# A change to a kernel

A Trainium2 kernel in raw Bass. Each change is traced through the code before it is run; then its result is given, and at the end why.

## The inputs

The reference program's inputs, by name, type and shape:

~~~text
L0_attn_a_hidden_states: float32 [2, 512, 256]
L0_attn_a_x_proj_w: float32 [48, 256]
L0_attn_a_dt_proj_w: float32 [256, 16]
L0_attn_a_dt_proj_b: float32 [256]
L0_attn_a_A_log: float32 [256, 16]
L0_attn_a_D: float32 [256]
L0_attn_b_gamma: float32 [256]
L0_attn_b_Wq: float32 [256, 2048]
L0_attn_b_Wkv: float32 [256, 256]
L0_attn_b_Wo: float32 [2048, 256]
L0_ffn_gate_w: float32 [16, 256]
L0_ffn_Wg: float32 [16, 256, 128]
L0_ffn_Wu: float32 [16, 256, 128]
L0_ffn_Wd: float32 [16, 128, 256]
L0_ffn_sWg: float32 [256, 256]
L0_ffn_sWu: float32 [256, 256]
L0_ffn_sWd: float32 [256, 256]
L1_attn_a_Wq: float32 [2048, 256]
L1_attn_a_Wk: float32 [512, 256]
L1_attn_a_Wv: float32 [512, 256]
L1_attn_a_Wo: float32 [256, 2048]
L1_attn_b_wq: float32 [256, 2048]
L1_attn_b_wk: float32 [256, 2048]
L1_attn_b_wv: float32 [256, 2048]
L1_attn_b_wo: float32 [2048, 256]
L1_ffn_gate_w: float32 [64, 256]
L1_ffn_w_gate: float32 [64, 256, 176]
L1_ffn_w_up: float32 [64, 256, 176]
L1_ffn_w_down: float32 [64, 176, 256]
L1_ffn_sw_gate: float32 [256, 352]
L1_ffn_sw_up: float32 [256, 352]
L1_ffn_sw_down: float32 [352, 256]
~~~

## The kernel

This version passes the check below. Parts that the changes do not touch are left out, as marked.

~~~python
from contextlib import ExitStack
import concourse.bass as bass
from concourse import mybir
F32 = mybir.dt.float32
BF16 = mybir.dt.bfloat16
F32R = mybir.dt.float32r
ALU = mybir.AluOpType
ACT = mybir.ActivationFunctionType
AX = mybir.AxisListType
P = 128
T, H = 1024, 256
SEQ = 512
NSEQ = T // SEQ
NT, NC = T // P, H // P
EPS = 1e-5
HEADS = 16
# ... lines 17 to 24 left out
GE = P // CAP
# ... lines 26 to 29 left out
    def __init__(self, nc, name, prime=0):
        self.sem = nc.alloc_semaphore(f"{name}_{nc.next_id()}")
        self.prime = prime
def sbuf(nc, name, shape, dtype):
    return nc.sbuf_tensor(f"{name}_{nc.next_id()}", shape, dtype)
def psum(nc, name, shape, dtype):
    return nc.psum_tensor(f"{name}_{nc.next_id()}", shape, dtype)
def wait(eng, count, n, i=0, per=0):
    if isinstance(i, int):
        n += i * per
        if n > 0:
            eng.wait_ge(count.sem, n + count.prime)
    else:
        assert n + count.prime > 0, (count.sem, n)
        eng.wait_ge(count.sem, i * per + (n + count.prime))
# ... lines 45 to 47 left out
def layer_norm(nc, g, gamma=None, again=False, split=False):
    rounds = 2 if again else 1
    stats, moved, rooted, normed, turned, kept_v, kept_a, high = counts = [
# ... lines 51 to 58 left out
    ):
        @block.vector
        def _(dve):
            for r in range(rounds):
# ... lines 63 to 73 left out
                for t in range(NT):
                    dve.tensor_scalar(g.xn[:, t, :], src[:, t, :], mv[:, t, 0:1], rstd[:, t:t + 1],
                                      ALU.subtract, ALU.mult).then_inc(normed.sem, 1)
            for c in range(NC):
                dve.wait_ge(turned.sem, c * NT + NT // 2)
# ... lines 79 to 84 left out
            for j in range(NC * NSEQ if split else 0):
                dve.wait_ge(high.sem, j + 1)
                c, cut = j // NSEQ, slice(j % NSEQ * SEQ, (j % NSEQ + 1) * SEQ)
                dve.tensor_tensor(g.xl[:, c, cut], g.xt[:, c, cut], g.xh[:, c, cut].bitcast(F32), ALU.subtract)
        @block.scalar
        def _(act):
# ... lines 91 to 93 left out
            for c in range(NC):
                act.wait_ge(turned.sem, (c + 1) * NT)
# ... lines 96 to 101 left out
                for s in range(NSEQ if split else 0):
                    act.wait_ge((kept_v, kept_a)[s].sem, c + 1)
                    cut = slice(s * SEQ, (s + 1) * SEQ)
                    act.activation(g.xh[:, c, cut], g.xt[:, c, cut], ACT.Copy).then_inc(high.sem, 1)
        @block.tensor
        def _(pe):
            for c in range(NC):
                for t in range(NT):
                    pe.wait_ge(normed.sem, NT * (rounds - 1) + t + 1)
                    pe.transpose(turn[:, c, t * P:(t + 1) * P], g.xn[:, t, c * P:(c + 1) * P],
                                 g.ident[:, :]).then_inc(turned.sem, 1)
    finish(nc, counts)
def selective_scan(nc, g, d):
# ... lines 115 to 140 left out
    ):
# ... lines 142 to 146 left out
        def _(sp):
            sp.dma_start(xw[:, :, :], d["xw"]).then_inc(c["loaded"].sem, 16)
            sp.dma_start(dtw[:, :], d["dtw"]).then_inc(c["loaded"].sem, 16)
            sp.dma_start(vecs[:, :], d["vecs"]).then_inc(c["loaded"].sem, 16)
            sp.dma_start(pick1[:, :], d["pick"]).then_inc(c["loaded"].sem, 16)
        @block.gpsimd
        def _(pool):
# ... lines 154 to 156 left out
            pool.sem_inc(c["read"].sem, c["read"].prime)
# ... lines 158 to 165 left out
        def _(pe):
# ... lines 167 to 181 left out
            pe.sem_inc(c["summed"].sem, c["summed"].prime)
            pe.wait_ge(c["split"].sem, 1)
# ... lines 184 to 204 left out
            for t in range(NT):
# ... lines 206 to 210 left out
                last.then_inc(c["turned"].sem, 1)
        @block.scalar
        def _(act):
            for s in range(NSEQ):
                act.wait_ge(c["projected"].sem, s + 1)
                act.activation(rows[:, s * SEQ:(s + 1) * SEQ], acc[0:XROWS, 0, s * SEQ:(s + 1) * SEQ],
                               ACT.Copy).then_inc(c["rows"].sem, 1)
# ... lines 218 to 230 left out
            act.sem_inc(c["copied"].sem, c["copied"].prime)
            with act.Fori(0, N_STATE // 2) as i:
                for k in range(2):
# ... lines 234 to 237 left out
                    for which, to in enumerate((bs, cs)):
# ... lines 239 to 243 left out
                        act.activation(to[:, k, :], wide[:, which, :], ACT.Copy).then_inc(c["copied"].sem, 1)
        @block.vector
        def _(dve):
# ... lines 247 to 259 left out
            dve.tensor_copy(stack[2 * HALF:A3, :], rest[2 * HALF:A3, :]).then_inc(c["split"].sem, 1)
# ... lines 261 to 270 left out
            dve.tensor_tensor(du[:, :, :], delta[:, :, :], g.xt[:, :, :], ALU.mult).then_inc(c["ready"].sem, 1)
            dve.wait_ge(c["ready"].sem, 1)
            dve.sem_inc(c["state"].sem, c["state"].prime)
            with dve.Fori(0, N_STATE // 2) as i:
                for k in range(2):
                    wait(dve, c["decay"], 2 * (k + 1), i, 4)
                    dve.memset(decay[:, k, :, 0:T:SEQ], 0.0).then_inc(c["zeroed"].sem, 1)
# ... lines 278 to 283 left out
                    for dc in range(NC):
                        wait(dve, c["driven"], 2 * k + dc + 1, i, 4)
                        wait(dve, c["read"], 2 * k + dc - 3, i, 4)
                        dve.tensor_tensor_scan(state[:, k, dc, :], decay[:, k, dc, :], drive[:, k, dc, :], 0.0,
                                               ALU.mult, ALU.add).then_inc(c["state"].sem, 1)
            for dc in range(NC):
                wait(dve, c["summed"], 2 * N_STATE - NC + dc + 1)
                wait(dve, c["read"], 2 * N_STATE)
                for s in range(NSEQ):
                    cut = slice(s * SEQ, (s + 1) * SEQ)
                    dve.scalar_tensor_tensor(state[:, 0, dc, cut], g.xt[:, dc, cut], dvec[:, dc:dc + 1],
                                             acc[:, dc, cut], ALU.mult, ALU.add).then_inc(c["gated"].sem, 1)
            for t in range(0, NT, 2):
                dve.wait_ge(c["turned"].sem, t + 2)
# ... lines 298 to 300 left out
def mixture(nc, g, d):
# ... lines 302 to 329 left out
    ):
        @block.sync
        def _(sp):
            sp.dma_start(router[:, :, :], d["router0"]).then_inc(c["loaded"].sem, 16)
            with sp.Fori(0, NU0 // 2) as i:
                for k in range(2):
                    src = d["w0"][bass.ds(2 * i + k, 1)].rearrange("o p n -> p (o n)")
                    wait(sp, c["gu_low"], k - 1, i, 2)
                    sp.dma_start(gu[:, k, :], src[:, 0:GU]).then_inc(gu_full[k].sem, 16)
                    wait(sp, c["d_low"], k - 1, i, 2)
                    sp.dma_start(wd[:, k, :], src[:, GU:]).then_inc(d_full[k].sem, 16)
        @block.tensor
        def _(pe):
            pe.sem_inc(c["down"].sem, c["down"].prime)
            pe.sem_inc(c["inner"].sem, c["inner"].prime)
# ... lines 345 to 350 left out
            def gate_up(i, n):
                k = n % 2
                wait(pe, c["gu_low"], n + 1, i, 2)
                for s in range(NSEQ):
                    wait(pe, c["prod"], 2 * n - 1 + s, i, 4)
                    cut = slice(s * SEQ, (s + 1) * SEQ)
# ... lines 357 to 364 left out
            def down(i, n):
                k = n % 2
                wait(pe, c["d_low"], n + 1, i, 2)
                for t in range(NT):
# ... lines 369 to 372 left out
                    cut = slice(t * P, (t + 1) * P)
# ... lines 374 to 388 left out
        def _(act):
            for n in ("silu", "high", "gu_high", "d_high"):
                act.sem_inc(c[n].sem, c[n].prime)
            def split_gu(i, n):
                wait(act, gu_full[n % 2], 16 * (n // 2) + 16, i, 16)
                wait(act, c["inner"], 2 * n - 2, i, 4)
                act.activation(gu_hi[:, n % 2, :], gu[:, n % 2, :], ACT.Copy).then_inc(c["gu_high"].sem, 1)
            def split_d(i, n):
                wait(act, d_full[n % 2], 16 * (n // 2) + 16, i, 16)
                wait(act, c["down"], 2 * n - 2, i, 4)
                act.activation(wd_hi[:, n % 2, :], wd[:, n % 2, :], ACT.Copy).then_inc(c["d_high"].sem, 1)
# ... lines 400 to 424 left out
        def _(pool):
            pool.sem_inc(c["gu_low"].sem, c["gu_low"].prime)
            pool.sem_inc(c["d_low"].sem, c["d_low"].prime)
            def split_gu(i, n):
                wait(pool, c["gu_high"], n + 1, i, 2)
                pool.tensor_tensor(gu_lo[:, n % 2, :], gu[:, n % 2, :], gu_hi[:, n % 2, :].bitcast(F32),
                                   ALU.subtract).then_inc(c["gu_low"].sem, 1)
            def split_d(i, n):
                wait(pool, c["d_high"], n + 1, i, 2)
                pool.tensor_tensor(wd_lo[:, n % 2, :], wd[:, n % 2, :], wd_hi[:, n % 2, :].bitcast(F32),
                                   ALU.subtract).then_inc(c["d_low"].sem, 1)
# ... lines 436 to 444 left out
        def _(dve):
            for n in ("prod", "low", "added"):
                dve.sem_inc(c[n].sem, c[n].prime)
# ... lines 448 to 453 left out
            def inner_low(i, n, s):
                wait(dve, c["high"], 2 * n + s + 1, i, 4)
                cut = slice(s * SEQ, (s + 1) * SEQ)
                dve.tensor_tensor(inner_lo[:, n % 2, cut], inner[:, s, :], inner_hi[:, n % 2, cut].bitcast(F32),
                                  ALU.subtract).then_inc(c["low"].sem, 1)
# ... lines 459 to 484 left out
            link(dve.scalar_tensor_tensor(left[:, :, :], left[:, :, :], 0.0, score[:, :, :], ALU.is_lt, ALU.mult))
# ... lines 486 to 488 left out
            link(dve.tensor_scalar(total[:, :], total[:, :], ROUTED_SCALE, None, ALU.mult))
            link(dve.tensor_tensor(weight[:, :, 0:NE0], left[:, :, :],
                                   total[:, :].unsqueeze(2).broadcast_to([P, NT, NE0]), ALU.mult))
# ... lines 492 to 508 left out
def attention(nc, g, d, name, kv_every, window):
    UNITS = HEADS * NSEQ
    U = 4 if kv_every == 4 else 2
    BODY = U * NSEQ
    LOOPS = HEADS // U - 1
    KVSLOTS = 2 if kv_every == 1 else 1
    NQ = SEQ // P
    groups = [[0, 1], [2, 3]] if window else [[0, 1], [2], [3]]
    NG = len(groups)
    keys = [list(range(max(0, t - 1) if window else 0, t + 1)) for t in range(NQ)]
    cols, psum_col, width = [], [], []
    for gr in groups:
        at = 0
        for t in gr:
            cols.append(sum(len(keys[s]) for s in range(t)) * P)
            psum_col.append(at)
            at += len(keys[t]) * P
        width.append(at)
    WIDTH = sum(width)
    def has_kv(m):
        return (m // NSEQ) % kv_every == 0
    def before(m, kind):
        if m < 0 and kv_every < HEADS:
            return before(m + BODY, kind) - before(BODY, kind)
        if m < 0:
            return m + NSEQ if kind == "rope" else NSEQ
        kv = sum(has_kv(j) for j in range(m))
        return kv if kind == "v" else m + kv
    per_rope = BODY if kv_every == HEADS else before(BODY, "rope")
# ... lines 538 to 574 stand in the diff
            return c["pt_" + mover[gi]], n * len(own) + own.index(gi) + 1, BODY * len(own)
        @block.sync
        def _(sp):
            sp.dma_start(ropes[:, 0], d["rope_q"]).then_inc(c["loaded"].sem, 16)
            sp.dma_start(ropes[:, 1], d["rope_k"]).then_inc(c["loaded"].sem, 16)
# ... lines 580 to 586 stand in the diff
                    kvh = h // kv_every
                    at = bass.ds(i * (U // kv_every) + kvh, 1)
                    wait(sp, c["vproj"], NSEQ * (kvh + 1 - KVSLOTS), i, per_v)
                    sp.dma_start(wkv[:, kvh % KVSLOTS].rearrange("p a c n -> p (a c) n"),
                                 d[name + "_kv"][at].rearrange("o p a c n -> p (o a c) n")) \
                        .then_inc(kv_full[kvh % KVSLOTS].sem, 16)
            if kv_every == HEADS:
                sp.dma_start(wkv[:, 0].rearrange("p a c n -> p (a c) n"),
                             d[name + "_kv"][0:1].rearrange("o p a c n -> p (o a c) n")).then_inc(kv_full[0].sem, 16)
            with sp.Fori(0, HEADS // U) as i:
                for h in range(U):
                    load(i, h)
            sp.dma_start(wo[:, :, :], d[name + "_o"]).then_inc(c["wo"].sem, 16)
        @block.tensor
        def _(pe):
            for n in ("proj", "vproj", "scores", "turned", "values"):
                pe.sem_inc(c[n].sem, c[n].prime)
            pe.wait_ge(c["ready"].sem, 1)
            def rope_unit(i, m, which):
                s = m % NSEQ
                r = before(m, "rope") + which
# ... lines 608 to 622 stand in the diff
                kvh = m // NSEQ // kv_every
                wait(pe, kv_full[kvh % KVSLOTS], 16 * (kvh // KVSLOTS) + 16, i, 16 * (U // kv_every) // KVSLOTS)
                wait(pe, c["vkept"], before(m, "v"), i, per_v)
                if not VBANK:
                    wait(pe, c["okept"], m - 1, i, BODY)
                for t in range(NQ):
                    for kc in range(NC):
                        last = pe.matmul(v_bank[:, t * P:(t + 1) * P],
                                         g.xt[:, kc, s * SEQ + t * P:s * SEQ + (t + 1) * P],
                                         wkv[:, kvh % KVSLOTS, 1, kc, :], start=(kc == 0), stop=(kc == NC - 1))
                last.then_inc(c["vproj"].sem, 1)
            def score(i, m, gi):
                s = m % NSEQ
                if gi == 0:
                    r = before(m + 1, "rope") if m >= 0 else 0
                    wait(pe, c["rotated"], r, i, per_rope)
                wait(pe, c["expd"], NG * (m - 1) + gi + 1, i, NG * BODY)
                for t in groups[gi]:
                    out = s_bank[gi][:, psum_col[t]:psum_col[t] + len(keys[t]) * P]
                    pe.matmul(out, q[:, s, t * P:(t + 1) * P],
                              k[:, s, keys[t][0] * P:(keys[t][-1] + 1) * P], start=True, stop=False)
                    lo = 0 if window and len(keys[t]) == 2 else 1
                    last = pe.matmul(out[:, (len(keys[t]) - 2 + lo) * P:], g.identb[:, :],
                                     mask[:, lo:, :].rearrange("p a n -> p (a n)"), start=False, stop=True)
                last.then_inc(c["scores"].sem, 1)
            def turn(i, n, gi):
                s = n % NSEQ
                wait(pe, c["normed"], NG * n + gi + 1, i, NG * BODY)
                j = NG * n + gi - 2
                cnt, at, per = turned_by(j // NG, j % NG)
                wait(pe, cnt, at, i, per)
# ... lines 654 to 661 stand in the diff
                s = n % NSEQ
                for e in ("v", "a"):
                    own = [j for j in range(NG) if mover[j] == e]
                    wait(pe, c["pt_" + e], (n + 1) * len(own), i, BODY * len(own))
                wait(pe, c["okept"], n, i, BODY)
                wait(pe, c["vkept"], before(n + 1, "v"), i, per_v)
                if not VBANK:
                    m = min(n + 2, UNITS - i * BODY) if isinstance(i, int) else n + 2
                    wait(pe, c["vkept"], before(m, "v"), i, per_v)
                order = [0, 2, 1, 3] if window else list(range(NQ))
                for j, x in enumerate(order):
                    to = min(x + 2, NQ) * P if window else SEQ
                    last = pe.matmul(o_bank[:, x * P:to], v[:, s, x, :], pt[:, s, x, x * P:to],
                                     start=(j == 0), stop=(j == NQ - 1))
                last.then_inc(c["values"].sem, 1)
            def slot(i, n):
                static = isinstance(i, int)
                live = lambda m: not static or 0 <= i * BODY + m < UNITS
                kv = lambda m: has_kv(m) and (kv_every < HEADS or static and i * BODY + m < NSEQ)
                for gi in range(NG):
                    if live(n + 1):
                        score(i, n + 1, gi)
                    if live(n):
                        turn(i, n, gi)
                if live(n + 3):
# ... lines 687 to 689 left out
                if live(n):
                    sum_values(i, n)
                if live(n + 2) and kv(n + 2):
# ... lines 693 to 700 left out
            pe.wait_ge(c["wo"].sem, 16)
            wait(pe, c["okept"], UNITS)
            for t in range(NT):
                for h in range(HEADS):
                    last = pe.matmul(banks[:, t // 2, (t % 2) * H:(t % 2 + 1) * H], o[:, h, t * P:(t + 1) * P],
                                     wo[:, h, :], start=(h == 0), stop=(h == HEADS - 1))
                last.then_inc(c["out"].sem, 1)
        def move_turned(eng, i, n, gi):
            s = n % NSEQ
            wait(eng, c["turned"], NG * n + gi + 1, i, NG * BODY)
            wait(eng, c["values"], n - 1, i, BODY)
            at = 0
            for t in groups[gi]:
                m = len(keys[t])
                src = t_bank[(NG * n + gi) % 2][:, at:at + m * P].rearrange("p (k q) -> p k q", q=P)
                dst = pt[:, s, keys[t][0]:keys[t][-1] + 1, t * P:(t + 1) * P]
                if mover[gi] == "v":
                    last = eng.tensor_copy(dst, src)
                else:
                    last = eng.activation(dst, src, ACT.Copy)
                at += m * P
# ... lines 722 to 729 stand in the diff
                wait(act, c["rotated"], r - 1, i, per_rope)
                act.activation(swap[0:P // 2, r % 2, :], p_bank[r % 2][P // 2:P, :], ACT.Copy)
                act.activation(swap[P // 2:P, r % 2, :], p_bank[r % 2][0:P // 2, :], ACT.Copy) \
                    .then_inc(c["swapped"].sem, 1)
            def exps(i, m, gi):
                s = m % NSEQ
                wait(act, c["peak"], NG * m + gi + 1, i, NG * BODY)
                wait(act, c["turned"], NG * (m - 2) + gi + 1, i, NG * BODY)
                for t in groups[gi]:
                    n = len(keys[t]) * P
                    last = act.activation(prob[:, s, cols[t]:cols[t] + n], s_bank[gi][:, psum_col[t]:psum_col[t] + n],
                                          ACT.Exp, bias=peak[:, s, t:t + 1], accum_out=sums[:, s, t:t + 1])
                last.then_inc(c["expd"].sem, 1)
            def slot(i, n):
                static = isinstance(i, int)
                live = lambda m: not static or 0 <= i * BODY + m < UNITS
                kv = lambda m: has_kv(m) and (kv_every < HEADS or static and i * BODY + m < NSEQ)
                for gi in range(NG):
                    if gi == NG - 1 and live(n):
                        move_turned(act, i, n, NG - 1)
                    if live(n + 1):
                        exps(i, n + 1, gi)
                if live(n + 3):
                    swap_halves(i, n + 3, 0)
                    if kv(n + 3):
                        swap_halves(i, n + 3, 1)
                if live(n):
                    wait(act, c["values"], n + 1, i, BODY)
                    h = n // NSEQ
                    s = n % NSEQ
                    at = bass.ds(i * U + h, 1) if not static else slice(i * U + h, i * U + h + 1)
                    act.activation(o[:, at, s * SEQ:(s + 1) * SEQ].rearrange("p a n -> p (a n)"), o_bank,
                                   ACT.Copy).then_inc(c["okept"].sem, 1)
                if live(n + 2) and kv(n + 2):
                    m = n + 2
                    wait(act, c["vproj"], before(m, "v") + 1, i, per_v)
# ... lines 766 to 771 stand in the diff
                for n in range(BODY):
                    slot(i, n)
            for n in range(BODY):
                slot(LOOPS, n)
        @block.vector
        def _(dve):
            dve.wait_ge(c["loaded"].sem, 48)
            dve.tensor_scalar(mask[:, :, :], mask1[:, :, :], NEG, None, ALU.mult) \
                .then_inc(c["ready"].sem, 1)
            for n in ("cosed", "sined", "pt_v"):
                dve.sem_inc(c[n].sem, c[n].prime)
            def peaks(i, m, gi):
                s = m % NSEQ
                wait(dve, c["scores"], NG * m + gi + 1, i, NG * BODY)
                wait(dve, c["expd"], NG * (m - 2) + gi + 1, i, NG * BODY)
                for t in groups[gi]:
                    last = dve.reduce_max(peak[:, s, t:t + 1],
                                          s_bank[gi][:, psum_col[t]:psum_col[t] + len(keys[t]) * P],
                                          axis=AX.X, negate=True)
                last.then_inc(c["peak"].sem, 1)
            def recips(i, m, gi):
                s = m % NSEQ
                wait(dve, c["expd"], NG * m + gi + 1, i, NG * BODY)
                cut = slice(groups[gi][0], groups[gi][-1] + 1)
                dve.reciprocal(recip[:, s, cut], sums[:, s, cut]).then_inc(c["recip"].sem, 1)
            def rotate(i, m, which):
                r = before(m, "rope") + which
                wait(dve, c["swapped"], r + 1, i, per_rope)
                wait(dve, c["rotated"], r - 1, i, per_rope)
                dve.tensor_tensor(cosed[:, r % 2, :], p_bank[r % 2], ropes[:, which, 0, :], ALU.mult) \
                    .then_inc(c["cosed"].sem, 1)
                dve.tensor_tensor(swap[:, r % 2, :], swap[:, r % 2, :], ropes[:, which, 1, :], ALU.mult) \
                    .then_inc(c["sined"].sem, 1)
            def slot(i, n):
                static = isinstance(i, int)
                live = lambda m: not static or 0 <= i * BODY + m < UNITS
                kv = lambda m: has_kv(m) and (kv_every < HEADS or static and i * BODY + m < NSEQ)
                for gi in range(NG):
                    if live(n + 1):
# ... lines 811 to 813 left out
                    if live(n) and mover[gi] == "v":
                        move_turned(dve, i, n, gi)
                if live(n + 1):
                    recips(i, n + 1, NG - 1)
                if live(n + 3):
                    rotate(i, n + 3, 0)
                    if kv(n + 3):
                        rotate(i, n + 3, 1)
            for n in range(-3, 0):
                slot(0, n)
            with dve.Fori(0, LOOPS) as i:
                for n in range(BODY):
                    slot(i, n)
            for n in range(BODY):
                slot(LOOPS, n)
            for t in range(0, NT, 2):
                dve.wait_ge(c["out"].sem, t + 2)
                x2 = g.x[:, t:t + 2, :].rearrange("p a h -> p (a h)")
# ... lines 832 to 845 stand in the diff
                r = before(m, "rope") + which
                wait(pool, c["sined"], r + 1, i, per_rope)
                wait(pool, c["cosed"], r + 1, i, per_rope)
                wait(pool, c["scores"], NG * (m - 1), i, NG * BODY)
                pool.tensor_tensor((k if which else q)[:, s, :], cosed[:, r % 2, :], swap[:, r % 2, :], ALU.add) \
                    .then_inc(c["rotated"].sem, 1)
            def slot(i, n):
                static = isinstance(i, int)
                live = lambda m: not static or 0 <= i * BODY + m < UNITS
                kv = lambda m: has_kv(m) and (kv_every < HEADS or static and i * BODY + m < NSEQ)
                if live(n + 1):
                    for gi in range(NG):
                        norms(i, n + 1, gi)
                if live(n + 3):
# ... lines 860 to 865 stand in the diff
                for n in range(BODY):
                    slot(i, n)
            for n in range(BODY):
                slot(LOOPS, n)
    finish(nc, c.values())
def capacity_mixture(nc, g, d):
    c = {n: Count(nc, n, p) for n, p in (
        ("loaded", 0), ("own_v", 0), ("logits", 0), ("shared_w", 0), ("peak", 0), ("expd", 0), ("masked", 0),
        ("places", 0), ("sparts", 0), ("routed", 0), ("sinner", 0), ("ssilu", 0), ("sprod", 0), ("based", 0),
        ("gu_even", 0), ("gu_odd", 0), ("d_even", 0), ("d_odd", 0),
        ("picked", 4), ("gathered", 4), ("buffered", 4), ("sloted", 4), ("spread0", 4), ("spread1", 4),
        ("kept0", 4), ("kept1", 4), ("inner", 4), ("silu", 4), ("acted", 4), ("turned", 4), ("moved", 4),
        ("down", 4), ("split", 4), ("summed", 4), ("chain", 0), ("parted", 0))}
    gu_full, d_full = (c["gu_even"], c["gu_odd"]), (c["d_even"], c["d_odd"])
    SENTINEL = 2.0
    BODY = 2
    LOOPS = NG1 // BODY - 1
    with ExitStack() as ctx:
        def sb(name, shape, dtype):
            return ctx.enter_context(sbuf(nc, name, shape, dtype))
        router = sb("router", [P, NC, NE1], F32)
        ranks1 = sb("ranks", [P, 2 * P], F32)
        ranks = sb("ranks_b", [P, 2 * P], BF16)
        slot1 = sb("slot1", [P, CAP], F32)
        own = sb("own", [P, GE * 3], F32)
        peak = sb("peak", [P, NT], F32)
        sums = sb("sums", [P, NT], F32)
        score = sb("score", [P, NT, NE1 + 2], F32)
        left = sb("left", [P, NT, NE1 + 2], F32)
        top = sb("top", [P, NT, 8], F32)
        maskb = sb("maskb", [P, NT, NE1], BF16)
        prior = sb("prior", [P, NT, NE1], BF16)
        place = sb("place", [P, NT, NE1], F32)
        wrest = sb("wrest", [P, NT, NE1], F32)
        wpart = sb("wpart", [P, NT, NE1], BF16)
        wparts = sb("wparts", [P, NT, NE1, 3], BF16)
        xrest = sb("xrest", [P, NT, H], F32)
        xparts = sb("xparts", [P, 3, NT, H], BF16)
        shgu = sb("shgu", [P, 2, NC, 2 * FF1], F32)
        shd = sb("shd", [HF1, NSH, H], F32)
        shsilu = sb("shsilu", [HF1, 2, SEQ], F32)
        shinner = sb("shinner", [HF1, NSH, T], F32)
        wgu = sb("wgu", [P, 2, GE, NC, 2 * FF1], F32)
        wd = sb("wd", [HF1, 2, GE, 2, H], F32)
        pick = sb("pick", [P, 2, NT, P], BF16)
        pickt = sb("pickt", [P, 2, T], BF16)
        buf = sb("buf", [P, 2, NC, P], F32)
        wtmp = sb("wtmp", [P, 2, GE * 3], F32)
        wslot = sb("wslot", [P, 2], F32)
        silu = sb("silu", [P, FF1], F32)
        acted = sb("acted", [P, FF1], F32)
        actt = sb("actt", [HF1, 2, P], F32)
        y = sb("y", [P, H], F32)
        yrest = sb("yrest", [P, H], F32)
        yparts = sb("yparts", [P, 2, 3, H], BF16)
        acc = ctx.enter_context(psum(nc, "acc", [P, NT, H], F32))
        banks = ctx.enter_context(psum(nc, "banks", [P, 4, SEQ], F32))
        block = ctx.enter_context(nc.Block())
        b_gather, b_weight = banks[:, 0, 0:NC * P], banks[:, 0, NC * P:NC * P + GE * 3]
        b_spread, b_inner = banks[:, 1, :], banks[:, 2, 0:2 * FF1]
# ... lines 926 to 929 left out
        def _(sp):
            for to, name in ((router[:, :, :], "router1"), (ranks1[:, :], "before"), (slot1[:, :], "slot1"),
                             (own[:, :], "own")):
                sp.dma_start(to, d[name]).then_inc(c["loaded"].sem, 16)
            sp.dma_start(shgu[:, :, :, :], d["shared1_gu"].rearrange("p a c n -> p a c n")).then_inc(c["shared_w"].sem, 16)
            sp.dma_start(shd[:, :, :], d["shared1_d"]).then_inc(c["shared_w"].sem, 16)
            with sp.Fori(0, NG1 // BODY) as i:
                for k in range(BODY):
                    at = bass.ds(BODY * i + k, 1)
                    wait(sp, c["inner"], k - 1, i, BODY)
                    sp.dma_start(wgu[:, k], d["w1_gu"][at].rearrange("o p e c n -> p (o e) c n")) \
                        .then_inc(gu_full[k].sem, 16)
                    wait(sp, c["down"], k - 1, i, BODY)
                    sp.dma_start(wd[:, k], d["w1_d"][at].rearrange("o p e c n -> p (o e) c n")) \
                        .then_inc(d_full[k].sem, 16)
        def live(i, m):
            return not isinstance(i, int) or 0 <= i * BODY + m < NG1
        @block.tensor
        def _(pe):
            for n in ("inner", "down", "gathered", "spread0", "spread1", "turned", "summed"):
                pe.sem_inc(c[n].sem, c[n].prime)
# ... lines 951 to 982 left out
            def gather(i, m):
# ... lines 984 to 993 left out
                at = bass.ds(BODY * i + m, 1) if not isinstance(i, int) else slice(BODY * i + m, BODY * i + m + 1)
# ... lines 995 to 1017 left out
            def turn(i, n):
                wait(pe, c["acted"], n + 1, i, BODY)
                wait(pe, c["split"], n, i, BODY)
                for j in range(2):
                    last = pe.transpose(b_turn[:, j * P:(j + 1) * P], acted[:, j * HF1:(j + 1) * HF1], g.ident[:, :])
                last.then_inc(c["turned"].sem, 1)
# ... lines 1024 to 1033 left out
            def sum_up(i, n):
                k = n % 2
                wait(pe, c["split"], n + 1, i, BODY)
# ... lines 1037 to 1067 left out
        def _(act):
            for n in ("buffered", "silu", "moved", "kept1"):
                act.sem_inc(c[n].sem, c[n].prime)
            act.wait_ge(c["peak"].sem, 1)
# ... lines 1072 to 1074 left out
            last.then_inc(c["expd"].sem, 1)
# ... lines 1076 to 1079 left out
            def slot(i, n):
# ... lines 1081 to 1086 left out
                if live(i, n):
# ... lines 1088 to 1090 left out
                    wait(act, c["turned"], n + 1, i, BODY)
# ... lines 1092 to 1094 left out
                if live(i, n + 1):
# ... lines 1096 to 1098 left out
                    act.activation(pickt[:, m % 2, SEQ:T], b_spread, ACT.Copy).then_inc(c["kept1"].sem, 1)
# ... lines 1100 to 1108 left out
        def _(dve):
            for n in ("picked", "sloted", "kept0", "acted", "split"):
                dve.sem_inc(c[n].sem, c[n].prime)
# ... lines 1112 to 1121 left out
            dve.reduce_max(peak[:, :], banks[:, 0, :].rearrange("p (t e) -> p t e", t=NT), axis=AX.X, negate=True) \
                .then_inc(c["peak"].sem, 1)
            dve.wait_ge(c["expd"].sem, 1)
# ... lines 1125 to 1142 left out
            def shared_product(n):
                j, s = n // NSEQ, n % NSEQ
                dve.wait_ge(c["ssilu"].sem, n + 1)
                dve.tensor_tensor(shinner[:, j, s * SEQ:(s + 1) * SEQ], shsilu[:, n % 2, :],
                                  b_sh[0:HF1, (n % 2) * 2 + 1, :], ALU.mult).then_inc(c["sprod"].sem, 1)
# ... lines 1148 to 1170 left out
            dve.sem_inc(c["parted"].sem, 1)
            def picks(i, m):
                wait(dve, c["spread1"], m - 1, i, BODY)
                at = bass.ds((BODY * i + m) * GE, GE) if not isinstance(i, int) \
# ... lines 1175 to 1180 left out
            def slot(i, n):
                if live(i, n + 1):
# ... lines 1183 to 1185 left out
                    wait(dve, c["split"], m - 1, i, BODY)
# ... lines 1187 to 1189 left out
                if live(i, n):
                    wait(dve, c["silu"], n + 1, i, BODY)
                    wait(dve, c["turned"], n, i, BODY)
# ... lines 1193 to 1201 left out
                if live(i, n):
# ... lines 1203 to 1206 left out
                    at = 4 * n if isinstance(i, int) else 4 * n
                    dve.tensor_scalar(y[:, :], b_out, wslot[:, k:k + 1], None, ALU.mult).then_inc(c["chain"].sem, 1)
                    wait(dve, c["chain"], at + 1, i, 4 * BODY)
                    dve.tensor_copy(yparts[:, k, 0, :], y[:, :]).then_inc(c["chain"].sem, 1)
                    wait(dve, c["chain"], at + 2, i, 4 * BODY)
                    dve.tensor_tensor(y[:, :], y[:, :], yparts[:, k, 0, :], ALU.subtract).then_inc(c["chain"].sem, 1)
                    wait(dve, c["chain"], at + 3, i, 4 * BODY)
                    dve.tensor_copy(yparts[:, k, 1, :], y[:, :]).then_inc(c["chain"].sem, 1)
                    wait(dve, c["chain"], at + 4, i, 4 * BODY)
                    dve.tensor_tensor(yparts[:, k, 2, :], y[:, :], yparts[:, k, 1, :], ALU.subtract) \
                        .then_inc(c["split"].sem, 1)
# ... lines 1218 to 1233 left out
def hybrid_layers_kernel(nc, ins, out):
    g = Shared()
    with (
        nc.sbuf_tensor("x", [P, NT, H], F32) as g.x,
        nc.sbuf_tensor("xn", [P, NT, H], F32) as g.xn,
        nc.sbuf_tensor("xt", [P, NC, T], F32) as g.xt,
        nc.sbuf_tensor("xh", [P, NC, T], F32R) as g.xh,
        nc.sbuf_tensor("xl", [P, NC, T], F32R) as g.xl,
        nc.sbuf_tensor("ident", [P, P], F32) as g.ident,
# ... lines 1243 to 1246 left out
        nc.sbuf_tensor("gamma", [P, NC], F32) as g.gamma,
    ):
        loaded, = counts = [Count(nc, "loaded")]
        with nc.Block() as block:
            @block.sync
            def _(sp):
                sp.dma_start(g.x[:, :, :], ins["x"]).then_inc(loaded.sem, 16)
                sp.dma_start(g.ident[:, :], ins["ident"]).then_inc(loaded.sem, 16)
                sp.dma_start(g.gamma[:, :], ins["gamma"]).then_inc(loaded.sem, 16)
                sp.wait_ge(loaded.sem, 48)
            @block.vector
            def _(dve):
                dve.memset(g.zeros[:, :], 0.0)
                dve.memset(g.eps[:, :], EPS)
                dve.memset(g.one[:, :], 1.0)
                dve.wait_ge(loaded.sem, 48)
                dve.tensor_copy(g.identb[:, :], g.ident[:, :])
        finish(nc, counts)
        stages(nc, g, ins)
        stored, = counts = [Count(nc, "stored")]
        with nc.Block() as block:
            @block.sync
            def _(sp):
                sp.dma_start(out, g.x[:, :, :]).then_inc(stored.sem, 16)
                sp.wait_ge(stored.sem, 16)
def stages(nc, g, ins):
    layer_norm(nc, g)
# ... lines 1274 to 1288 stand in the diff
def kernel(**inputs):
    import numpy as np
    import concourse.bacc as bacc
    from concourse.bass_utils import run_bass_kernel_spmd
    a = {k: np.asarray(v) for k, v in inputs.items()}
    def chunks(w):
        w = w.reshape(*w.shape[:-2], -1, P, w.shape[-1])
        return np.moveaxis(w, -3, -2)
    def heads(w):
        return np.moveaxis(chunks(w).reshape(P, NC, -1, P), 2, 0)
    def tokens(x):
        return x.reshape(NT, P, H).transpose(1, 0, 2)
    arrays = {}
    arrays["x"] = tokens(a["L0_attn_a_hidden_states"].reshape(T, H))
    arrays["ident"] = np.eye(P, dtype=np.float32)
    arrays["gamma"] = a["L0_attn_b_gamma"].reshape(NC, P).T
    w = a["L0_attn_a_x_proj_w"].T
    bc, dt = w[:, DT_RANK:], w[:, :DT_RANK]
    arrays["xw"] = chunks(np.concatenate([bc, bc, bc, dt], 1))
    dtw = np.zeros((XROWS, H), np.float32)
    dtw[XROWS - DT_RANK:] = a["L0_attn_a_dt_proj_w"].T
    arrays["dtw"] = dtw
    arrays["vecs"] = np.concatenate([
        a["L0_attn_a_dt_proj_b"].reshape(NC, P).T, a["L0_attn_a_D"].reshape(NC, P).T,
        a["L0_attn_a_A_log"].reshape(NC, P, N_STATE).transpose(1, 0, 2).reshape(P, -1)], 1)
    arrays["pick"] = np.tile(np.eye(2 * N_STATE, dtype=np.float32), (3, 1))
    gate, up, down = (a["L0_ffn_" + n] for n in ("Wg", "Wu", "Wd"))
    sgate, sup, sdown = (a["L0_ffn_s" + n] for n in ("Wg", "Wu", "Wd"))
    gate = np.concatenate([gate, sgate.reshape(H, 2, FF0).transpose(1, 0, 2)])
    up = np.concatenate([up, sup.reshape(H, 2, FF0).transpose(1, 0, 2)])
    down = np.concatenate([down, sdown.reshape(2, FF0, H)])
    arrays["w0"] = np.concatenate([chunks(gate).reshape(NU0, P, -1), chunks(up).reshape(NU0, P, -1), down], 2)
    arrays["router0"] = chunks(a["L0_ffn_gate_w"].T)
    inv = 1.0 / np.float32(10000.0) ** (np.arange(0, P, 2, dtype=np.float32) / np.float32(P))
    angle = np.arange(SEQ, dtype=np.float32)[None, :] * inv.astype(np.float32)[:, None]
    cos, sin = np.cos(angle), np.sin(angle)
    rope = np.stack([np.concatenate([cos, cos]), np.concatenate([-sin, sin])], 1)
    arrays["rope_k"] = rope
    arrays["rope_q"] = rope * np.float32(P ** -0.5)
    q, k = np.arange(P)[:, None], np.arange(P)[None, :]
    arrays["mask"] = np.concatenate([np.where(k > q, 0, 1), np.where(k > q, 1, 0)], 1).astype(np.float32)
    pairs = np.concatenate([np.arange(0, P, 2), np.arange(1, P, 2)])
    def unpaired(w):
        return w.T.reshape(H, -1, P)[:, :, pairs].reshape(H, -1)
    kv = a["L0_attn_b_Wkv"]
    weights = {
        "mqa": (a["L0_attn_b_Wq"], kv[:, :P], kv[:, P:], a["L0_attn_b_Wo"]),
        "gqa": (unpaired(a["L1_attn_a_Wq"]), unpaired(a["L1_attn_a_Wk"]), a["L1_attn_a_Wv"].T, a["L1_attn_a_Wo"].T),
        "mha": tuple(a["L1_attn_b_" + n] for n in ("wq", "wk", "wv", "wo")),
    }
    for n, (wq, wk, wv, wo) in weights.items():
        arrays[n + "_q"] = heads(wq)
        arrays[n + "_kv"] = np.stack([heads(wk), heads(wv)], 2)
        arrays[n + "_o"] = wo.reshape(HEADS, P, H).transpose(1, 0, 2)
    gu = chunks(np.concatenate([a["L1_ffn_w_gate"], a["L1_ffn_w_up"]], 2))
    arrays["w1_gu"] = gu.reshape(NG1, GE, P, NC, 2 * FF1).transpose(0, 2, 1, 3, 4)
    arrays["w1_d"] = a["L1_ffn_w_down"].reshape(NG1, GE, 2, HF1, H).transpose(0, 3, 1, 2, 4)
    arrays["shared1_gu"] = np.stack([chunks(a["L1_ffn_sw_gate"]), chunks(a["L1_ffn_sw_up"])], 1)
    arrays["shared1_d"] = a["L1_ffn_sw_down"].reshape(NSH, HF1, H).transpose(1, 0, 2)
# ... lines 1348 to 1364 left out
~~~

## The check

Each version is built for the chip and then run in the instruction-level simulator with its race detector on. The run must end, and the outputs must be finite and agree with the reference within bounds. A version can fail by a data race, a semaphore race, a deadlock, NaN or inf, wrong values, a read of memory that it has not written, or a refusal by the build. The simulator fills memory that was never written with NaN and refuses most reads of bytes that still belong to an earlier tile. The race detector takes semaphore waits and drains, with what follows from them, as order. Queue order serves between TensorE's matmuls and transposes, except in the row-tile case below; on another engine it does not order a compute instruction's write after an earlier compute instruction's read, whatever the distance. It also counts as data races, when nothing orders them, two engines on one PSUM bank and 32-partition quadrant, reads included; two matmuls from different row tiles of one tiling mode into one bank and quadrant; and two Pool instructions in which different Q7 cores both read or both write the same 16 partitions, the cores being counted from each operand's start partition. A wait on an engine's compute instruction covers its earlier compute instructions. Most reads of SBUF or PSUM bytes last written under another tensor's name are refused, padding included.

## Change 1, to the kernel above

~~~diff
--- before.py
+++ after.py
@@ -538,37 +538,44 @@
     per_v = 0 if kv_every == HEADS else before(BODY, "v")
     c = {n: Count(nc, n, p) for n, p in (
         ("loaded", 0), ("wo", 0), ("wq_even", 0), ("wq_odd", 0), ("kv_even", 0), ("kv_odd", 0), ("ready", 0), ("turns", 0),
+        ("wq_high", 2), ("wq_low", 2), ("wk_high", 2), ("wk_low", 2),
         ("proj", 8), ("swapped", 4), ("cosed", 6), ("sined", 4), ("rotated", 6),
         ("vproj", 4), ("vkept", 4), ("scores", 8), ("peak", 0), ("expd", 8), ("recip", 0), ("normed", 0),
         ("turned", 8), ("pt_v", 8), ("pt_a", 8), ("values", 6), ("okept", 4), ("out", 0))}
     wq_full, kv_full = (c["wq_even"], c["wq_odd"]), (c["kv_even"], c["kv_odd"])
     VBANK = window
-    with (
-        sbuf(nc, "wo", [P, HEADS, H], F32) as wo,
-        sbuf(nc, "wq", [P, 2, NC, P], F32) as wq,
-        sbuf(nc, "wkv", [P, KVSLOTS, 2, NC, P], F32) as wkv,
-        sbuf(nc, "ropes", [P, 2, 2, SEQ], F32) as ropes,
-        sbuf(nc, "mask1", [P, 2, P], F32) as mask1,
-        sbuf(nc, "mask", [P, 2, P], BF16) as mask,
-        sbuf(nc, "q", [P, NSEQ, SEQ], F32) as q,
-        sbuf(nc, "k", [P, NSEQ, SEQ], F32) as k,
-        sbuf(nc, "v", [P, NSEQ, NQ, P], F32) as v,
-        sbuf(nc, "swap", [P, 2, SEQ], F32) as swap,
-        sbuf(nc, "cosed", [P, 2, SEQ], F32) as cosed,
-        sbuf(nc, "prob", [P, NSEQ, WIDTH], F32) as prob,
-        sbuf(nc, "pt", [P, NSEQ, NQ, SEQ], F32) as pt,
-        sbuf(nc, "peak", [P, NSEQ, NQ], F32) as peak,
-        sbuf(nc, "sums", [P, NSEQ, NQ], F32) as sums,
-        sbuf(nc, "recip", [P, NSEQ, NQ], F32) as recip,
-        sbuf(nc, "o", [P, HEADS, T], F32) as o,
-        psum(nc, "banks", [P, 8, SEQ], F32) as banks,
-        nc.Block() as block,
-    ):
+    with ExitStack() as ctx:
+        def sb(name, shape, dtype):
+            return ctx.enter_context(sbuf(nc, name, shape, dtype))
+        wo = sb("wo", [P, HEADS, H], F32)
+        wq = sb("wq", [P, 2, NC, P], F32)
+        wkv = sb("wkv", [P, KVSLOTS, 2, NC, P], F32)
+        wq_hi = sb("wq_hi", [P, 2, NC, P], F32R)
+        wq_lo = sb("wq_lo", [P, 2, NC, P], F32R)
+        wk_hi = sb("wk_hi", [P, KVSLOTS, NC, P], F32R)
+        wk_lo = sb("wk_lo", [P, KVSLOTS, NC, P], F32R)
+        ropes = sb("ropes", [P, 2, 2, SEQ], F32)
+        mask1 = sb("mask1", [P, 2, P], F32)
+        mask = sb("mask", [P, 2, P], BF16)
+        q = sb("q", [P, NSEQ, SEQ], F32)
+        k = sb("k", [P, NSEQ, SEQ], F32)
+        v = sb("v", [P, NSEQ, NQ, P], F32)
+        swap = sb("swap", [P, 2, SEQ], F32)
+        cosed = sb("cosed", [P, 2, SEQ], F32)
+        prob = sb("prob", [P, NSEQ, WIDTH], F32)
+        pt = sb("pt", [P, NSEQ, NQ, SEQ], F32)
+        peak = sb("peak", [P, NSEQ, NQ], F32)
+        sums = sb("sums", [P, NSEQ, NQ], F32)
+        recip = sb("recip", [P, NSEQ, NQ], F32)
+        o = sb("o", [P, HEADS, T], F32)
+        banks = ctx.enter_context(psum(nc, "banks", [P, 8, SEQ], F32))
+        block = ctx.enter_context(nc.Block())
         s_bank = [banks[:, j, :] for j in range(NG)]
         t_bank = [banks[:, 3 + j, :] for j in range(2)]
         p_bank = [banks[:, 5 + j, :] for j in range(2)]
         o_bank = banks[:, 7, :]
         v_bank = banks[:, 2, :] if VBANK else o_bank
+        diag = g.xn[:, 0:NSEQ * NQ // 2, :].rearrange("p a (b n) -> p (a b) n", n=P)
         mover = ["v", "a"] if window else ["v", "v", "a"]
         def turned_by(n, gi):
             own = [j for j in range(NG) if mover[j] == mover[gi]]
@@ -580,7 +587,7 @@
             sp.dma_start(mask1[:, :, :], d["mask"].rearrange("p (a n) -> p a n", a=2)).then_inc(c["loaded"].sem, 16)
             def load(i, h):
                 at = bass.ds(i * U + h, 1) if not isinstance(i, int) else slice(i * U + h, i * U + h + 1)
-                wait(sp, c["proj"], before(NSEQ * h - 3, "rope") + 1, i, per_rope)
+                wait(sp, c["wq_low"], h - 1, i, U)
                 sp.dma_start(wq[:, h % 2], d[name + "_q"][at].rearrange("o p c n -> p (o c) n")) \
                     .then_inc(wq_full[h % 2].sem, 16)
                 if has_kv(NSEQ * h) and kv_every < HEADS:
@@ -608,15 +615,17 @@
                 wait(pe, c["cosed"], r - 1, i, per_rope)
                 if which == 0:
                     h = m // NSEQ
-                    wait(pe, wq_full[h % 2], 16 * (h // 2) + 16, i, 16 * U // 2)
-                    w = wq[:, h % 2]
+                    wait(pe, c["wq_low"], h + 1, i, U)
+                    hi, lo = wq_hi[:, h % 2], wq_lo[:, h % 2]
                 else:
                     kvh = m // NSEQ // kv_every
-                    wait(pe, kv_full[kvh % KVSLOTS], 16 * (kvh // KVSLOTS) + 16, i, 16 * (U // kv_every) // KVSLOTS)
-                    w = wkv[:, kvh % KVSLOTS, 0]
+                    wait(pe, c["wk_low"], kvh + 1, i, U // kv_every)
+                    hi, lo = wk_hi[:, kvh % KVSLOTS], wk_lo[:, kvh % KVSLOTS]
+                cut = slice(s * SEQ, (s + 1) * SEQ)
                 for kc in range(NC):
-                    last = pe.matmul(p_bank[r % 2], w[:, kc, :], g.xt[:, kc, s * SEQ:(s + 1) * SEQ],
-                                     start=(kc == 0), stop=(kc == NC - 1))
+                    pe.matmul(p_bank[r % 2], hi[:, kc, :], g.xh[:, kc, cut], start=(kc == 0), stop=False)
+                    pe.matmul(p_bank[r % 2], hi[:, kc, :], g.xl[:, kc, cut], start=False, stop=False)
+                    last = pe.matmul(p_bank[r % 2], lo[:, kc, :], g.xh[:, kc, cut], start=False, stop=(kc == NC - 1))
                 last.then_inc(c["proj"].sem, 1)
             def value_unit(i, m):
                 s = m % NSEQ
@@ -654,8 +663,9 @@
                 at = 0
                 for t in groups[gi]:
                     for x in range(len(keys[t])):
-                        last = pe.transpose(t_bank[(NG * n + gi) % 2][:, at:at + P],
-                                            prob[:, s, cols[t] + x * P:cols[t] + (x + 1) * P], g.ident[:, :])
+                        last = pe.matmul(t_bank[(NG * n + gi) % 2][:, at:at + P],
+                                         prob[:, s, cols[t] + x * P:cols[t] + (x + 1) * P], diag[:, s * NQ + t, :],
+                                         start=True, stop=True)
                         at += P
                 last.then_inc(c["turned"].sem, 1)
             def sum_values(i, n):
@@ -722,8 +732,19 @@
             last.then_inc(c["pt_" + mover[gi]].sem, 1)
         @block.scalar
         def _(act):
-            for n in ("swapped", "expd", "pt_a", "okept", "vkept"):
+            for n in ("swapped", "expd", "pt_a", "okept", "vkept", "wq_high", "wk_high"):
                 act.sem_inc(c[n].sem, c[n].prime)
+            def weights_high(i, m):
+                h = m // NSEQ
+                wait(act, wq_full[h % 2], 16 * (h // 2) + 16, i, 16 * U // 2)
+                wait(act, c["proj"], before(m - 3, "rope") + 1, i, per_rope)
+                act.activation(wq_hi[:, h % 2], wq[:, h % 2], ACT.Copy).then_inc(c["wq_high"].sem, 1)
+                if has_kv(m) and (kv_every < HEADS or m == 0):
+                    kvh = h // kv_every
+                    wait(act, kv_full[kvh % KVSLOTS], 16 * (kvh // KVSLOTS) + 16, i, 16 * (U // kv_every) // KVSLOTS)
+                    wait(act, c["proj"], before((kvh - KVSLOTS) * kv_every * NSEQ + 1, "rope") + 2, i, per_rope)
+                    act.activation(wk_hi[:, kvh % KVSLOTS], wkv[:, kvh % KVSLOTS, 0], ACT.Copy) \
+                        .then_inc(c["wk_high"].sem, 1)
             def swap_halves(i, m, which):
                 r = before(m, "rope") + which
                 wait(act, c["proj"], r + 1, i, per_rope)
@@ -766,6 +787,9 @@
                     wait(act, c["values"], m - 1, i, BODY)
                     act.activation(v[:, m % NSEQ].rearrange("p t n -> p (t n)"), v_bank, ACT.Copy) \
                         .then_inc(c["vkept"].sem, 1)
+                if n % NSEQ == 1 and live(n + 5):
+                    weights_high(i, n + 5)
+            weights_high(0, 0)
             for n in range(-3, 0):
                 slot(0, n)
             with act.Fori(0, LOOPS) as i:
@@ -832,14 +856,26 @@
                 dve.tensor_tensor(x2, x2, banks[:, t // 2, :], ALU.add)
         @block.gpsimd
         def _(pool):
-            pool.sem_inc(c["rotated"].sem, c["rotated"].prime)
+            for n in ("rotated", "wq_low", "wk_low"):
+                pool.sem_inc(c[n].sem, c[n].prime)
+            def weights_low(i, m):
+                h = m // NSEQ
+                wait(pool, c["wq_high"], h + 1, i, U)
+                pool.tensor_tensor(wq_lo[:, h % 2], wq[:, h % 2], wq_hi[:, h % 2].bitcast(F32), ALU.subtract) \
+                    .then_inc(c["wq_low"].sem, 1)
+                if has_kv(m) and (kv_every < HEADS or m == 0):
+                    kvh = h // kv_every
+                    k = kvh % KVSLOTS
+                    wait(pool, c["wk_high"], kvh + 1, i, U // kv_every)
+                    pool.tensor_tensor(wk_lo[:, k], wkv[:, k, 0], wk_hi[:, k].bitcast(F32), ALU.subtract) \
+                        .then_inc(c["wk_low"].sem, 1)
             def norms(i, m, gi):
                 s = m % NSEQ
                 wait(pool, c["recip"], NG * m + gi + 1, i, NG * BODY)
+                wait(pool, c["turned"], NG * (m - 2) + gi + 1, i, NG * BODY)
                 pool.sem_inc(c["turns"].sem, 1)
                 for t in groups[gi]:
-                    part = prob[:, s, cols[t]:cols[t] + len(keys[t]) * P]
-                    last = pool.tensor_scalar(part, part, recip[:, s, t:t + 1], None, ALU.mult)
+                    last = pool.tensor_scalar(diag[:, s * NQ + t, :], g.ident[:, :], recip[:, s, t:t + 1], None, ALU.mult)
                 last.then_inc(c["normed"].sem, 1)
             def rotated(i, m, which):
                 s = m % NSEQ
@@ -860,6 +896,9 @@
                     rotated(i, n + 3, 0)
                     if kv(n + 3):
                         rotated(i, n + 3, 1)
+                if n % NSEQ == 1 and live(n + 5):
+                    weights_low(i, n + 5)
+            weights_low(0, 0)
             for n in range(-3, 0):
                 slot(0, n)
             with pool.Fori(0, LOOPS) as i:
@@ -1274,15 +1313,15 @@
     selective_scan(nc, g, ins)
     layer_norm(nc, g, split=True)
     mixture(nc, g, ins)
-    layer_norm(nc, g, gamma=g.gamma, again=True)
+    layer_norm(nc, g, gamma=g.gamma, again=True, split=True)
     attention(nc, g, ins, "mqa", kv_every=HEADS, window=False)
     layer_norm(nc, g, split=True)
     mixture(nc, g, ins)
-    layer_norm(nc, g)
+    layer_norm(nc, g, split=True)
     attention(nc, g, ins, "gqa", kv_every=4, window=False)
     layer_norm(nc, g)
     capacity_mixture(nc, g, ins)
-    layer_norm(nc, g)
+    layer_norm(nc, g, split=True)
     attention(nc, g, ins, "mha", kv_every=1, window=True)
     layer_norm(nc, g)
     capacity_mixture(nc, g, ins)
~~~

### Trace

1. The hunks in order.
- Counts `wq_high`, `wq_low`, `wk_high`, `wk_low` appear, each with prime 2.
- The `with` list becomes an ExitStack, with new F32R tensors `wq_hi`, `wq_lo`, `wk_hi`, `wk_lo`. `diag` is a view of `g.xn`.
- The SP load of `wq` waits on `wq_low` instead of `proj`.
- `rope_unit` waits on `wq_low` or `wk_low` and runs three F32R matmuls per `kc` into `p_bank[r % 2]`.
- `turn` uses a matmul of `prob` against `diag` in place of a transpose into `t_bank`.
- ACT gains `weights_high`, called as `weights_high(0, 0)` and at the end of `slot` for unit `n + 5`.
- Pool gains `weights_low`, called likewise. `norms` writes `diag` and waits on `turned`.
- `stages` adds `split=True` before each attention.

2. Space for mqa, per partition:
- `wo` 16384, `wq` 2048, `wkv` 2048, the four new tensors 6144, `ropes` 8192, masks 1536.
- `q`, `k`, `v` 12288, `swap` and `cosed` 8192, `prob` 10240, `pt` 16384, `o` 65536, small tensors 96. The sum is 149088.
- The five printed large globals add 40960 and the two identities 768, giving 190816.
- The Trainium skill's SBUF page leaves about 208 KiB, 212992 bytes. The shape of `g.zeros` is left out, so the total cannot be closed exactly, but about 22,000 bytes remain. For mha, `KVSLOTS` = 2 adds 4096 and the narrower `prob` takes off 3072.

3. Does `diag` have the right shape and owner? `g.xn[:, 0:4, :]` split with n=128 gives eight blocks, and `s * NQ + t` runs from 0 to 7. Pool writes each block under `g.xn` before `normed`, and `turn` waits for `normed` at `NG * n + gi + 1`. The previous readers of `g.xn` are the layer norm's transposes, whose `turned` counts are waited for by the evacuations there. Before block s is rewritten for unit m, Pool waits for `turned` at `NG * (m - 2) + gi + 1`, the group of the same s. With NG=3 and m=2 that is gi+1 above the prime, exactly the turn of unit 0, group gi. This closes.

4. Is the arithmetic of `turn` the same? The matmul gives `prob.T @ diag`, keys by queries, each query column scaled by its `recip`. `prob` itself stays unnormalised, and nothing else in the printed code reads it. Each piece has `start=True, stop=True` on disjoint columns, so the cleared bits touch no open sum. `normed` follows `recip`, which follows `expd`, so `prob` is also complete. Values agree.

5. Are the F32R operands ready for PE? `wq_hi` is written by ACT (`wq_high`). Pool waits for `wq_high` at h+1, writes `wq_lo`, and increments `wq_low`, for which PE waits at h+1. `g.xh` and `g.xl` are filled by `split=True`. GpSimd touches only SBUF here. The products hi·xh, hi·xl and lo·xh form one group with `start` on the first. Nothing is wrong.

6. Can `wq_hi` be overwritten while PE reads it? For m=4 (head 2, slot 0), ACT waits for `proj` at `before(1) + 1` = 3 in mqa. The order of projections is q0, k0, q1, k1, so the third is q1, the last reader of head 0. For m=6, `before(3) + 1` = 6 is q3, the last reader of head 1. `wq_lo` inherits this through `wq_high`.

7. Can SP overwrite `wq` too early? The load of head h waits for `wq_low` at h−1, so head 2 waits for one completed low part, that of head 0, after both ACT and Pool have read it. h=0 and h=1 need sem values 1 and 2, met by the prime. For `wkv`, SP still waits on `vproj`; PE reaches a head's value unit after its K rope unit, which waited on `wk_low`, so both readers of the K half are done.

8. Is each head split exactly once in mqa? U=2, BODY = 2·2 = 4, LOOPS = 16/2 − 1 = 7, UNITS = 32.
- `weights_high(0, 0)` does head 0.
- Prologue n=−3 has −3 % 2 = 1, so m=2, head 1. n=−1 gives m=4, head 2.
- Loop i=0: n=1 gives m=6, head 3; n=3 gives m=8, head 4.
- Loop i=3: heads 9 and 10.
- Loop i=6, the last trip: n=1 gives 24+6 = 30, head 15. n=3 gives 24+8 = 32, head 16.

9. Does `live` suppress head 16? It is `not static or 0 <= i * BODY + m < UNITS`. Inside `Fori`, `i` is not an int, so `static` is False and `live(8)` is True. The call is emitted and executes on trip 6. The older lookahead, `n + 3`, reached at most 24+6 = 30, so it never passed the end; `n + 5` does.

10. What does ACT wait for there? h = 8//2 = 4, and `wait(act, wq_full[h % 2], 16 * (h // 2) + 16, i, 16 * U // 2)` gives `wq_even` ≥ 48 + 16·6 = 144, prime 0. SP runs `Fori(0, HEADS // U)`, eight trips, with h=0 loading slot 0 once per trip. The total is 8·16 = 128. Nothing else increments `wq_even`, so the wait for 144 is never met. ACT stops before its static tail slots, and PE, Pool and DVE then starve for `expd`, `swapped` and `okept`.

11. Does another layer escape it? gqa has U=4, BODY=8, LOOPS=3: the largest loop unit is 16 + 7 + 5 = 28, head 14, and the static tail gives m=30 and rejects 32. mha has U=2 and would meet the same 144 against 128. mqa runs before both.

12. Could something fail earlier in mqa? Prologue waits are satisfiable: m=2 needs `proj` 2 after ACT's own slot has already waited for k0, and m=4 needs the third, issued by PE in slot −2. The `wk` split happens only at m=0, since `kv_every` equals HEADS. No race was found in steps 3 to 7. The hang on `wq_even` is certain on every schedule, so the forecast is that the run stops in mqa on the last loop trip, with ACT waiting for a ninth load that SP never issues.

Verdict before the run: it deadlocks (chance of passing: 3 in 100).

### Result

The version deadlocked.

~~~text
DeadlockException: Deadlock detected!
simulate(): machine quiescent with 7 timeline(s) still parked — deadlock:
  The program has branches, so an instruction said to be still to come may never run.
  Core 0: ACT is stuck at I-2693 (EventSemaphore, just before kernel.py:741): wq_even_1756 (Sem102) is 128 and must be >= 144. Everything found on this core that adds to it has run; SP I-1827 (DMACopy, kernel.py:591) is the last in program order.
  Core 0: PL is stuck at I-3217 (TensorTensor, kernel.py:864): wq_high_1762 (Sem108) is 18 and must be >= 19. ACT I-2615 (Activation, kernel.py:741) adds 1 on each pass of its loop, and ACT is stuck in that loop at I-2693; 1 more instruction would add to it.
  Core 0: DVE is stuck at I-2972 (Reciprocal, kernel.py:820): expd_1775 (Sem121) is 95 and must be >= 96. ACT I-2528 (Activation, kernel.py:761) adds 1 on each pass of its loop, and ACT is stuck in that loop at I-2693; 20 more instructions would add to it.
  Core 0: SP is stuck at I-3275 (EventSemaphore, just after kernel.py:606): barrier_Pool_Activation_PE_DVE_SP_release (Sem97) is 0 and must be >= 1. PL I-3278 (EventSemaphore, just before kernel.py:46) would add 4, but comes 29 instructions after I-3217, where PL is stuck; 22 more instructions would add to it.
  Core 0: PE is stuck at I-2231 (EventSemaphore, just before kernel.py:684): pt_v_1779 (Sem125) is 65 and must be >= 66. DVE I-2975 (TensorCopy, kernel.py:728) would add 1, but comes 2 instructions after I-2972, where DVE is stuck; 6 more instructions would add to it.
~~~

## Trying a fix

Steps 8 to 10 found it: ACT's `wq_even` is 128 after eight loads and must be 144 for head 16. Pool's `wq_high` 18 is prime 2 plus sixteen heads. A repair must keep both loop lookaheads below `UNITS`; the step 11 slip in mha goes too.

~~~diff
--- before.py
+++ after.py
@@ -788,6 +788,6 @@
                     act.activation(v[:, m % NSEQ].rearrange("p t n -> p (t n)"), v_bank, ACT.Copy) \
                         .then_inc(c["vkept"].sem, 1)
-                if n % NSEQ == 1 and live(n + 5):
-                    weights_high(i, n + 5)
+                if n % NSEQ == 0 and live(n + 4):
+                    weights_high(i, n + 4)
             weights_high(0, 0)
             for n in range(-3, 0):
@@ -897,6 +897,6 @@
                     if kv(n + 3):
                         rotated(i, n + 3, 1)
-                if n % NSEQ == 1 and live(n + 5):
-                    weights_low(i, n + 5)
+                if n % NSEQ == 0 and live(n + 4):
+                    weights_low(i, n + 4)
             weights_low(0, 0)
             for n in range(-3, 0):
~~~

In mqa and mha the prologue splits head 1, the loop heads 2 to 15, ending at unit 24 + 2 + 4 = 30; the tail rejects 32. gqa loops to head 13 and its tail adds 14 and 15. Splitting one slot later still precedes `rope_unit` in PE's next slot, and its waits look backward. The later attentions and their F32R accuracy have not yet run, which is the main risk. Chance of passing: 86 in 100.

The patched version passed the check.

The pass confirms that no call for a head past the last is left, and that mqa, gqa and mha complete within bounds. It does not test the `diag` hunk alone, and the patched version was not run on a chip. The patch cures the fault and keeps the whole split. It gives up one slot of lead between splitting a head and projecting it. Both new calls serve all three attentions, so the code shows no further place to mend.

## Why change 1 failed

A wait above the total of all increments never ends. The rule comes from the code and the message. A chip would hang too, as the Trainium skill's page on hangs lists unsatisfiable semaphore waits as a cause. Before the change PE's `rope_unit` waited for the weights itself, and its lookahead of three units never passed the last head, so the missing bound on a dynamic index did no harm.

The trace in hindsight. The trace's forecast was right, and steps 8 to 10 decided it. One clause of step 10 is false: "PE, Pool and DVE then starve for `expd`, `swapped` and `okept`". Of these only `expd` is reported, for DVE. Pool is stuck on `wq_high`, which step 10 did not foresee although head 16 also reaches `weights_low`, and PE is stuck on `pt_v`. Step 2 left the total open because the shape of `g.zeros` is left out; the failing run reached the simulator in mqa, and the patched version passed, so space was not the obstacle. The `diag` path of steps 3 and 4 now has a completed run behind it, though not one that tests it alone. The hang that step 11 expects in mha was never run by itself, since mqa stopped first.

To carry over. When a software-pipelined loop gains a longer lookahead whose bounds guard works only for a static index, compute the largest unit reached on the last dynamic trip and compare its wait with the producer's total increments.
